# A change to a kernel

A Trainium2 kernel in Tile. Each change is traced through the code before it is run; then its result is given, and at the end why.

## The inputs

From the reference program:

~~~python
kernel_name = 'mk_sandwich_d2_jaxref_r8_bb7b89'
~~~

The reference program's inputs, by name, type and shape:

~~~text
L0_attn_hidden_states: float32 [4, 512, 256]
L0_attn_in_proj_w: float32 [4640, 256]
L0_attn_z_bias: float32 [256]
L0_attn_conv_w: float32 [4352, 4]
L0_attn_conv_b: float32 [4352]
L0_attn_D: float32 [32]
L0_attn_out_proj_w: float32 [256, 256]
L0_attn_norm1_w: float32 [256]
L0_attn_norm2_w: float32 [256]
L0_attn_gate_w: float32 [1024, 256]
L0_attn_up_w: float32 [1024, 256]
L0_attn_down_w: float32 [256, 1024]
L0_ffn_w_router: float32 [256, 8]
L0_ffn_w_fc: float32 [8, 256, 256]
L0_ffn_w_proj: float32 [8, 256, 256]
L1_attn_in_proj_w: float32 [512, 256]
L1_attn_gate_proj_w: float32 [512, 256]
L1_attn_out_proj_w: float32 [256, 512]
L1_attn_conv_weight: float32 [512, 4]
L1_attn_conv_bias: float32 [512]
L1_attn_dt_w: float32 [8, 64]
L1_attn_dt_b: float32 [8]
L1_attn_A_log: float32 [8, 64]
L1_attn_B: float32 [8, 64]
L1_attn_C: float32 [8, 64]
L1_attn_D: float32 [8, 64]
L1_ffn_gate: float32 [8, 256]
L1_ffn_expert_bias: float32 [8]
L1_ffn_w1: float32 [8, 128, 256]
L1_ffn_w2: float32 [8, 256, 128]
L1_ffn_w3: float32 [8, 128, 256]
L1_ffn_shared_w1: float32 [128, 256]
L1_ffn_shared_w2: float32 [256, 128]
L1_ffn_shared_w3: float32 [128, 256]
~~~

## The kernel

This version passes the check below. Lines that stand in the diff are not repeated here, as marked.

~~~python
from contextlib import ExitStack
import concourse.bass as bass
import concourse.tile as tile
from concourse import mybir
from concourse.masks import make_identity
from concourse._compat import with_exitstack
F32 = mybir.dt.float32
BF16 = mybir.dt.bfloat16
AF = mybir.ActivationFunctionType
ALU = mybir.AluOpType
AX = mybir.AxisListType
PSUM = bass.MemoryType.PSUM
B, L, DM = 4, 512, 256
P = 128
NC = L // P
# ... lines 16 to 22 stand in the diff
]
OFF, _o = {}, 0
for _n, _w in COLS:
    OFF[_n] = _o
    _o += _w
NCOL = _o
@with_exitstack
def tile_layers(
    ctx: ExitStack,
    tc: tile.TileContext,
    x_in: bass.AP,
    cols: bass.AP,
    w_in: bass.AP,
    w_out: bass.AP,
    w_gate: bass.AP,
    w_up: bass.AP,
    w_down: bass.AP,
    w_router: bass.AP,
    w_fc: bass.AP,
    w_proj: bass.AP,
    w1_in: bass.AP,
    w1_gate: bass.AP,
    w1_out: bass.AP,
    dt_w: bass.AP,
    dt_b: bass.AP,
    f_gate: bass.AP,
    f_bias: bass.AP,
    f_w1: bass.AP,
    f_w3: bass.AP,
    f_w2: bass.AP,
    s_w1: bass.AP,
    s_w3: bass.AP,
    s_w2: bass.AP,
    out: bass.AP,
):
# ... lines 58 to 67 stand in the diff
        xs.append(xt)
    nc.sync.dma_start(out=xs[0], in_=x_in[0].rearrange("(c p) d -> p c d", p=P))
    col = base.tile([P, NCOL], F32, tag="col", name="col")
    nc.sync.dma_start(out=col, in_=cols)
    def cv(name, i=0):
# ... lines 73 to 89 stand in the diff
        for c in range(NC):
            V.bn_stats(st[:, c, :], src[:, c, :])
            V.bn_aggr(mv[:, c, :], st[:, c, :])
        return mv
    def rsqrt(src, tag):
        ve = small.tile([P, NC], F32, tag=tag + "e", name=tag + "e")
        V.tensor_scalar_add(ve, src, EPS)
        r = small.tile([P, NC], F32, tag=tag, name=tag)
        G.tensor_tensor(r, ve, nhalf, ALU.pow)
        return r
    def norm_to(dst, src, mv, r, c):
        V.tensor_scalar(dst, src, mv[:, c, 0:1], r[:, c : c + 1], ALU.subtract, ALU.mult)
    def transposed(dst, tiles, scale=None):
        for k in range(2):
            p = ps("pj")
            for c in range(NC):
                T.transpose(p[:, c * P : (c + 1) * P], tiles[c][:, k * P : (k + 1) * P], ident)
            if scale is None:
                S.copy(dst[:, k, :], p)
            else:
                S.activation(dst[:, k, :], p, AF.Copy, scale=scale(k))
    def layernorm_T(pool, b):
        mv = stats(xs[b])
        r = rsqrt(mv[:, :, 1], "rs")
        xn = pool.tile([P, NC, DM], F32, tag="n4", name="xn", bufs=3)
        for c in range(NC):
            norm_to(xn[:, c, :], xs[b][:, c, :], mv, r, c)
        xT = pool.tile([P, 2, L], F32, tag="xT", name="xT", bufs=2)
        transposed(xT, [xn[:, c, :] for c in range(NC)])
        return xT
    def add_layernorm(pool, b, r_sb):
        mv = stats(r_sb)
        r = rsqrt(mv[:, :, 1], "rs")
        for c in range(NC):
            o = pool.tile([P, DM], F32, tag="lno", name="lno", bufs=2)
            norm_to(o, r_sb[:, c, :], mv, r, c)
            V.tensor_tensor(xs[b][:, c, :], xs[b][:, c, :], o, ALU.add)
    def conv(dst, p, w, bias):
        S.activation(dst, p, AF.Identity, bias=bias, scale=w(3))
        for s in (1, 2, 3):
            V.scalar_tensor_tensor(dst[:, s:], p[:, : L - s], w(3 - s), dst[:, s:], ALU.mult, ALU.add)
    def log1p_exp(pool, z_ps, shape, tag, bias=None):
        e = pool.tile(shape, F32, tag=tag + "e", name=tag + "e", bufs=1)
        if bias is None:
            S.activation(e, z_ps, AF.Abs)
        else:
            S.activation(e, z_ps, AF.Abs, bias=bias)
        S.activation(e, e, AF.Exp, scale=-1.0)
        u = pool.tile(shape, F32, tag=tag + "u", name=tag + "u", bufs=1)
        V.tensor_scalar_add(u, e, 1.0)
        d = pool.tile(shape, F32, tag=tag + "d", name=tag + "d", bufs=1)
        V.scalar_tensor_tensor(d, u, -1.0, e, ALU.add, ALU.subtract)
        S.activation(u, u, AF.Ln)
        V.tensor_tensor(u, u, d, ALU.subtract)
        return u
    def top1(l, pool, tag):
        shape = [P, NC, 8]
        m = pool.tile([P, NC], F32, tag=tag + "m", name=tag + "m")
        V.tensor_reduce(m, l, AX.X, ALU.max)
        r = pool.tile(shape, F32, tag=tag + "r", name=tag + "r")
        V.tensor_tensor(r, l, m.unsqueeze(2).to_broadcast(shape), ALU.is_equal)
        V.tensor_tensor(r, r, rev.unsqueeze(1).to_broadcast(shape), ALU.mult)
        q = pool.tile([P, NC], F32, tag=tag + "q", name=tag + "q")
        V.tensor_reduce(q, r, AX.X, ALU.max)
        V.tensor_tensor(r, r, q.unsqueeze(2).to_broadcast(shape), ALU.is_equal)
        return m, r
    def top2(l, pool):
        m1, o1 = top1(l, pool, "ta")
        l2 = pool.tile([P, NC, 8], F32, tag="tl", name="tl")
        V.scalar_tensor_tensor(l2, o1, -3e38, l, ALU.mult, ALU.add)
        m2, o2 = top1(l2, pool, "tb")
        return m1, o1, m2, o2
    def router(xT, w):
        p = ps("pj")
        lg = p[:, : NC * 8].rearrange("p (c e) -> p c e", e=8)
        for c in range(NC):
            for k in range(2):
                T.matmul(lg[:, c, :], xT[:, k, c * P : (c + 1) * P], w[:, k, :], start=(k == 0), stop=(k == 1))
        return lg
    def weights_T(wt, pool):
        p = ps("pj")
        for c in range(NC):
            T.transpose(p[:8, c * P : (c + 1) * P], wt[:, c, :], ident)
        wT = pool.tile([8, L], F32, tag="wT", name="wT", bufs=2)
        S.copy(wT, p[:8, :])
        return wT
    def rows(pt):
        return pt.rearrange("p (c d) -> p c d", d=DM)
    h1s = [base.tile([P, NC, DM], F32, tag=f"h{b}", name=f"h{b}") for b in range(B)]
    ffw = base.tile([P, 2, 1024], F32, tag="ffg", name="ffg")
    ffu = base.tile([P, 2, 1024], F32, tag="ffu", name="ffu")
    ffd = base.tile([P, 8, DM], F32, tag="ffd", name="ffd")
# ... lines 182 to 187 stand in the diff
        load_win(0, 512)
        load_win(4608, 4640)
        for b in range(1, B):
            nc.scalar.dma_start(out=xs[b], in_=x_in[b].rearrange("(c p) d -> p c d", p=P))
        for g in range(NG):
            load_win(512 + g * 256, 768 + g * 256)
            load_win(2560 + g * 256, 2816 + g * 256)
        wo = w0.tile([P, 2, DM], F32, tag="wo", name="wo")
        nc.sync.dma_start(out=wo, in_=w_out)
        nc.sync.dma_start(out=ffw, in_=w_gate)
        nc.sync.dma_start(out=ffu, in_=w_up)
        nc.sync.dma_start(out=ffd, in_=w_down)
        tri_u = w0.tile([P, P], F32, tag="tri_u", name="tri_u")
        G.memset(tri_u, 1.0)
        G.affine_select(out=tri_u, in_=tri_u, compare_op=ALU.is_ge, fill=0.0, base=0,
                        pattern=[[1, P]], channel_multiplier=-1)
        tri_s = w0.tile([P, P], F32, tag="tri_s", name="tri_s")
        G.memset(tri_s, 1.0)
        G.affine_select(out=tri_s, in_=tri_s, compare_op=ALU.is_gt, fill=0.0, base=0,
# ... lines 207 to 233 stand in the diff
            mv = stats(x)
            r = rsqrt(mv[:, :, 1], "rs")
            q = small.tile([P, NC], F32, tag="q", name="q")
            V.tensor_tensor(q, mv[:, :, 1], r, ALU.mult)
            V.tensor_tensor(q, q, r, ALU.mult)
            r2 = rsqrt(q, "rq")
            V.tensor_tensor(r2, r2, r, ALU.mult)
            us = []
            for c in range(NC):
                norm_to(h0[:, c, :], x[:, c, :], mv, r, c)
                u = wk.tile([P, DM], F32, tag="u", name="u", bufs=4)
                norm_to(u, x[:, c, :], mv, r2, c)
                us.append(u)
            uT = wk.tile([P, 2, L], F32, tag="uT", name="uT", bufs=2)
            transposed(uT, us, lambda k: cv("norm1", k))
            def proj(col0, n=P):
                p = ps("pj")
                for k in range(2):
                    T.matmul(p[:n, :], win[:, k, col0 : col0 + n], uT[:, k, :], start=(k == 0), stop=(k == 1))
                return p
            p = ps("pj")
            dt = p[:, : NC * NH].rearrange("p (c h) -> p c h", h=NH)
            for c in range(NC):
                for k in range(2):
# ... lines 258 to 295 stand in the diff
                conv(BT, proj(512 + pr * P), lambda t: cv("cw", m * 4 + t), cv("cb", m))
# ... lines 297 to 377 stand in the diff
                    c = c2 * 2 + i
                    for k in range(2):
                        T.matmul(p[:, i * DM : (i + 1) * DM], gT[:, k, c * P : (c + 1) * P], wo[:, k, :],
                                 start=(k == 0), stop=(k == 1))
                V.tensor_tensor(h0[:, c2 * 2 : c2 * 2 + 2, :], h0[:, c2 * 2 : c2 * 2 + 2, :], rows(p), ALU.add)
    def store(b):
# ... lines 384 to 393 stand in the diff
    w1i = weight(w1_in, "w1i")
    w1g = weight(w1_gate, "w1g")
    w1o = weight(w1_out, "w1o")
    dtw = weight(dt_w, "dtw")
    dtb = weight(dt_b, "dtb")
    fg = weight(f_gate, "fg")
    fb = weight(f_bias, "fb")
    fw1 = weight(f_w1, "fw1", BF16)
    fw3 = weight(f_w3, "fw3", BF16)
    fw2 = weight(f_w2, "fw2", BF16)
    sw1 = weight(s_w1, "sw1")
    sw3 = weight(s_w3, "sw3")
    sw2 = weight(s_w2, "sw2")
    for b in range(B):
        h1 = h1s[b]
        mv = stats(h1)
        q = small.tile([P, NC], F32, tag="q", name="q")
        V.tensor_tensor(q, mv[:, :, 0], mv[:, :, 0], ALU.mult)
        V.tensor_tensor(q, q, mv[:, :, 1], ALU.add)
        r = rsqrt(q, "rs")
        v = wk.tile([P, NC, DM], F32, tag="n4", name="v", bufs=3)
        for c in range(NC):
            V.tensor_scalar_mul(v[:, c, :], h1[:, c, :], r[:, c : c + 1])
        vT = wk.tile([P, 2, L], F32, tag="xT", name="vT", bufs=2)
        transposed(vT, [v[:, c, :] for c in range(NC)], lambda k: cv("norm2", k))
        hT = [wk.tile([P, 4, L], F32, tag="q8", name=f"hT{i}", bufs=3) for i in range(2)]
        for f in range(8):
            gp, up = ps("cb"), ps("df")
            for p, w in ((gp, ffw), (up, ffu)):
                for k in range(2):
                    T.matmul(p, w[:, k, f * P : (f + 1) * P], vT[:, k, :], start=(k == 0), stop=(k == 1))
            sg = wk.tile([P, L], F32, tag="s2", name="sg", bufs=3)
            S.activation(sg, gp, AF.Silu)
            V.tensor_tensor(hT[f // 4][:, f % 4, :], sg, up, ALU.mult)
        for c2 in range(2):
            p = ps("pj")
            for i in range(2):
                c = c2 * 2 + i
                for f in range(8):
                    T.matmul(p[:, i * DM : (i + 1) * DM], hT[f // 4][:, f % 4, c * P : (c + 1) * P], ffd[:, f, :],
                             start=(f == 0), stop=(f == 7))
            V.tensor_tensor(h1[:, c2 * 2 : c2 * 2 + 2, :], h1[:, c2 * 2 : c2 * 2 + 2, :], rows(p), ALU.add)
        add_layernorm(wk, b, h1)
    def route0(b):
        xT = layernorm_T(wk, b)
        lg = small.tile([P, NC, 8], F32, tag="lg", name="lg")
        V.tensor_copy(lg, router(xT, wr))
        m1, o1, m2, o2 = top2(lg, small)
        V.tensor_tensor(m2, m2, m1, ALU.subtract)
        e = small.tile([P, NC], F32, tag="e", name="e")
        S.activation(e, m2, AF.Exp)
        p1 = small.tile([P, NC], F32, tag="p1", name="p1")
        V.tensor_scalar_add(p1, e, 1.0)
        V.reciprocal(p1, p1)
        V.tensor_tensor(e, e, p1, ALU.mult)
        shape = [P, NC, 8]
        V.tensor_tensor(o1, o1, p1.unsqueeze(2).to_broadcast(shape), ALU.mult)
        V.tensor_tensor(o2, o2, e.unsqueeze(2).to_broadcast(shape), ALU.mult)
        V.tensor_tensor(o1, o1, o2, ALU.add)
        return xT, weights_T(o1, wk)
    nxt = route0(0)
    for b in range(B):
        xT, wT = nxt
        if b + 1 < B:
            nxt = route0(b + 1)
        acc = [ps("cb"), ps("cb"), ps("df"), ps("df")]
        pend = []
        def flush(n):
            while len(pend) > n:
                i, h = pend.pop(0)
                for c in range(NC):
                    T.matmul(acc[c][:, :DM], h[:, c * P : (c + 1) * P], pj[:, i // 2, i % 2, :],
                             start=(i == 0), stop=(i == 15))
        for e in range(8):
            wb = ps("y")
            T.matmul(wb, sel8[:, e, :], wT, start=True, stop=True)
            wbs = wk.tile([P, L], F32, tag="a2", name="wbs", bufs=2)
            S.copy(wbs, wb)
            for d in range(2):
                p = ps("pj")
                for k in range(2):
                    T.matmul(p, fc[:, e, k, d * P : (d + 1) * P], xT[:, k, :], start=(k == 0), stop=(k == 1))
                rl = wk.tile([P, L], F32, tag="s2", name="rl", bufs=3)
                S.activation(rl, p, AF.Relu)
                h = wk.tile([P, L], F32, tag="h", name="h", bufs=4)
                V.tensor_tensor(h, rl, wbs, ALU.mult)
                V.tensor_tensor(h, h, rl, ALU.mult)
                pend.append((e * 2 + d, h))
                flush(1)
        flush(0)
        rsb = wk.tile([P, NC, DM], F32, tag="n4", name="rsb", bufs=3)
        for c in range(NC):
            S.copy(rsb[:, c, :], acc[c][:, :DM])
        add_layernorm(wk, b, rsb)
    sel2 = w2.tile([8, 4, 2, 64], F32, tag="sel2", name="sel2")
    G.memset(sel2, 1.0)
    G.affine_select(out=sel2, in_=sel2, compare_op=ALU.is_equal, fill=0.0, base=0,
                    pattern=[[-2, 4], [-1, 2], [0, 64]], channel_multiplier=1)
    An = w2.tile([P, 4], F32, tag="An", name="An")
    S.activation(An, col[:, OFF["alog"] : OFF["alog"] + 4], AF.Exp)
    V.tensor_scalar_mul(An, An, -1.0)
    for b in range(B):
        xT = layernorm_T(wk, b)
        X = wk.tile([P, 4, L], F32, tag="q8", name="X", bufs=3)
        Gt = wk.tile([P, 4, L], F32, tag="q8", name="Gt", bufs=3)
        for m in range(4):
            p = ps("pj")
            for k in range(2):
                T.matmul(p, w1i[:, k, m * P : (m + 1) * P], xT[:, k, :], start=(k == 0), stop=(k == 1))
            cx = wk.tile([P, L], F32, tag="s2", name="cx", bufs=3)
            conv(cx, p, lambda t, m=m: cv("cw1", m * 4 + t), cv("cb1", m))
            S.activation(X[:, m, :], cx, AF.Silu)
        dp = ps("y")
        for m in range(4):
            T.matmul(dp[:8, :], dtw[:, m, :], X[:, m, :], start=(m == 0), stop=(m == 3))
        dts = wk.tile([8, L], F32, tag="dts", name="dts", bufs=1)
        l1p = log1p_exp(wk, dp[:8, :], [8, L], "sq", bias=dtb)
        V.tensor_scalar(dts, dp[:8, :], dtb, 0.0, ALU.add, ALU.max)
        V.tensor_tensor(dts, dts, l1p, ALU.add)
        for m in range(4):
            p = ps("pj")
            for k in range(2):
                T.matmul(p, w1g[:, k, m * P : (m + 1) * P], xT[:, k, :], start=(k == 0), stop=(k == 1))
            S.activation(Gt[:, m, :], p, AF.Sigmoid)
        cm = wk.tile([P, 4, L], F32, tag="q8", name="cm", bufs=3)
        for m in range(4):
            db = ps("cb")
            T.matmul(db, sel2[:, m, :, :].rearrange("p a c -> p (a c)"), dts, start=True, stop=True)
            a = wk.tile([P, L], F32, tag="a2", name="a", bufs=2)
            S.activation(a, db, AF.Exp, scale=An[:, m : m + 1])
            u = wk.tile([P, L], F32, tag="h", name="uu", bufs=4)
            V.scalar_tensor_tensor(u, db, cv("B1", m), X[:, m, :], ALU.mult, ALU.mult)
            s = wk.tile([P, L], F32, tag="h", name="ss", bufs=4)
            V.tensor_tensor_scan(s, a, u, 0.0, ALU.mult, ALU.add)
            t = wk.tile([P, L], F32, tag="h", name="t", bufs=4)
            S.activation(t, X[:, m, :], AF.Copy, scale=cv("D1", m))
            V.scalar_tensor_tensor(t, s, cv("C1", m), t, ALU.mult, ALU.add)
            G.tensor_tensor(cm[:, m, :], t, Gt[:, m, :], ALU.mult)
        rsb = wk.tile([P, NC, DM], F32, tag="n4", name="rsb", bufs=3)
        for c2 in range(2):
            p = ps("df")
            for i in range(2):
                c = c2 * 2 + i
                for m in range(4):
                    T.matmul(p[:, i * DM : (i + 1) * DM], cm[:, m, c * P : (c + 1) * P], w1o[:, m, :],
                             start=(m == 0), stop=(m == 3))
            S.copy(rsb[:, c2 * 2 : c2 * 2 + 2, :], rows(p))
        add_layernorm(wk, b, rsb)
    def route1(b):
        xT = layernorm_T(wk, b)
        sc = small.tile([P, NC, 8], F32, tag="lg", name="sg")
        S.activation(sc, router(xT, fg), AF.Sigmoid)
        sel = small.tile([P, NC, 8], F32, tag="sel", name="sel")
        V.tensor_tensor(sel, sc, fb.unsqueeze(1).to_broadcast([P, NC, 8]), ALU.add)
        _, o1, _, o2 = top2(sel, small)
        V.tensor_tensor(o1, o1, o2, ALU.add)
        V.tensor_tensor(o1, o1, sc, ALU.mult)
        return xT, weights_T(o1, wk)
    nxt = route1(0)
    for b in range(B):
        xT, wT = nxt
        if b + 1 < B:
            nxt = route1(b + 1)
        def gated(dst, w1, w3, rhs):
            gp, up = ps("cb"), ps("df")
            for p, w in ((gp, w1), (up, w3)):
                for k in range(2):
                    T.matmul(p, w[:, k, :], rhs[:, k, :], start=(k == 0), stop=(k == 1))
            sg = wk.tile([P, L], F32, tag="s2", name="sg", bufs=3)
            S.activation(sg, gp, AF.Silu)
            V.tensor_tensor(dst, sg, up, ALU.mult)
        hs = wk.tile([P, L], F32, tag="hs", name="hs")
        gated(hs, sw1, sw3, xT)
        he = wk.tile([P, 8, L], BF16, tag="q8", name="he", bufs=3)
        for e in range(8):
            wb = ps("y")
            T.matmul(wb, sel8[:, e, :], wT, start=True, stop=True)
            xb = wk.tile([P, 2, L], BF16, tag="xb", name="xb", bufs=2)
            V.tensor_tensor(xb, xT, wb.unsqueeze(1).to_broadcast([P, 2, L]), ALU.mult)
            gated(he[:, e, :], fw1[:, e, :, :], fw3[:, e, :, :], xb)
        rsb = wk.tile([P, NC, DM], F32, tag="n4", name="rsb", bufs=3)
        for c2 in range(2):
            p = ps("pj")
            for i in range(2):
                c = c2 * 2 + i
                o = p[:, i * DM : (i + 1) * DM]
                T.matmul(o, hs[:, c * P : (c + 1) * P], sw2, start=True, stop=False)
                for e in range(8):
                    T.matmul(o, he[:, e, c * P : (c + 1) * P], fw2[:, e, :], start=False, stop=(e == 7))
            S.copy(rsb[:, c2 * 2 : c2 * 2 + 2, :], rows(p))
        add_layernorm(wk, b, rsb)
        store(b)
def _arranged(i):
    import numpy as np
    def f(n):
        return np.asarray(i[n])
    def kt(w, k):
        return np.ascontiguousarray(w.reshape(k, P, -1).transpose(1, 0, 2))
# ... lines 592 to 604 stand in the diff
            cols(f(z + "A_log").reshape(-1)),
            cols(f(z + "B").reshape(-1)),
            cols(f(z + "C").reshape(-1)),
            cols(f(z + "D").reshape(-1)),
        ],
        axis=1,
    )
    dtw = f(z + "dt_w")
    placed = np.zeros((P, 4, 8), dtw.dtype)
    for h in range(8):
        r = (h % 2) * 64
        placed[r : r + 64, h // 2, h] = dtw[h]
    g = "L1_ffn_"
    per_expert = lambda w: np.ascontiguousarray(w.reshape(8, 2, P, -1).transpose(2, 0, 1, 3))
# ... lines 619 to 625 stand in the diff
        "w_down": kt(f(a + "down_w").T, 8),
        "w_router": kt(f("L0_ffn_w_router"), 2),
        "w_fc": per_expert(f("L0_ffn_w_fc")),
        "w_proj": per_expert(f("L0_ffn_w_proj")),
        "w1_in": kt(f(z + "in_proj_w").T, 2),
        "w1_gate": kt(f(z + "gate_proj_w").T, 2),
        "w1_out": kt(f(z + "out_proj_w").T, 4),
        "dt_w": placed,
        "dt_b": np.ascontiguousarray(f(z + "dt_b").reshape(8, 1)),
        "f_gate": kt(f(g + "gate").T, 2),
        "f_bias": np.ascontiguousarray(np.broadcast_to(f(g + "expert_bias"), (P, 8))),
        "f_w1": per_expert(f(g + "w1").transpose(0, 2, 1)),
        "f_w3": per_expert(f(g + "w3").transpose(0, 2, 1)),
        "f_w2": np.ascontiguousarray(f(g + "w2").transpose(2, 0, 1)),
        "s_w1": kt(f(g + "shared_w1").T, 2),
        "s_w3": kt(f(g + "shared_w3").T, 2),
        "s_w2": np.ascontiguousarray(f(g + "shared_w2").T),
    }
def kernel(**inputs):
    import numpy as _np
    import concourse.bacc as _bacc
    import concourse.tile as _tile
    from concourse import mybir as _mybir
    from concourse.bass_utils import run_bass_kernel_spmd as _run
    nc = _bacc.Bacc("TRN2", target_bir_lowering=False, num_devices=1)
    arrays, args = {}, []
    for name, a in _arranged(inputs).items():
        a = _np.ascontiguousarray(a)
        arrays[f"in_{name}_dram"] = a
        args.append(nc.dram_tensor(f"in_{name}_dram", a.shape, _mybir.dt.from_np(a.dtype), kind="ExternalInput").ap())
    o = nc.dram_tensor("out_0_dram", (B, L, DM), _mybir.dt.float32, kind="ExternalOutput").ap()
    with _tile.TileContext(nc) as tc:
        tile_layers(tc, *args, o)
    r = _run(nc, [arrays], core_ids=[0])
    return r.results[0]["out_0_dram"]
~~~

## The check

Each version is built for the chip and then run in the instruction-level simulator with its race detector on. The run must end, and the outputs must be finite and agree with the reference within bounds. A version can fail by a data race, a semaphore race, a deadlock, NaN or inf, wrong values, a read of memory that it has not written, or a refusal by the build. The simulator fills memory that was never written with NaN and refuses most reads of bytes that still belong to an earlier tile. Tile gives a tile its slot at its first write; tiles of one tag take their slots in the order in which the code first writes them, while other ready work may be reordered; a deadlock over slots is found when the kernel is built.

## Change 1, to the kernel above

~~~diff
--- before.py
+++ after.py
@@ -16,7 +16,6 @@
 NH = 32
 NG = 8
 EPS = 1e-5
-NEG = -1e30
 COLS = [
     ("norm1", 2), ("norm2", 2), ("zb", 2), ("cw", 34 * 4), ("cb", 34), ("D0", 2),
     ("cw1", 16), ("cb1", 4), ("alog", 4), ("B1", 4), ("C1", 4), ("D1", 4),
@@ -58,10 +57,12 @@
     nc = tc.nc
     V, S, G, T = nc.vector, nc.scalar, nc.gpsimd, nc.tensor
     base = ctx.enter_context(tc.tile_pool(name="base", bufs=1))
-    psum = ctx.enter_context(tc.tile_pool(name="psum", bufs=1, space=PSUM))
     small = ctx.enter_context(tc.tile_pool(name="small", bufs=2))
-    def ps(tag):
-        return psum.tile([P, 512], F32, tag=tag, name=f"ps_{tag}", bufs={"pj": 3, "cb": 2, "df": 2, "y": 1}[tag])
+    banks = [None]
+    held = {"pj": 3, "cb": 2, "df": 2, "y": 1}
+    def ps(tag, n=1):
+        bufs = 1 if n > 1 or tag in ("yA", "yB") else min(held[tag], 2 if banks[0].name == "psum0" else 9)
+        return banks[0].tile([P, n * 512], F32, tag=tag, name=f"ps_{tag}", bufs=bufs)
     xs = []
     for b in range(B):
         xt = base.tile([P, NC, DM], F32, tag=f"x{b}", name=f"x{b}")
@@ -73,17 +74,11 @@
         return col[:, OFF[name] + i : OFF[name] + i + 1]
     ident = base.tile([P, P], F32, tag="ident", name="ident")
     make_identity(nc, ident)
-    identb = base.tile([P, P], BF16, tag="identb", name="identb")
-    V.tensor_copy(identb, ident)
     nhalf = base.tile([P, NC], F32, tag="nhalf", name="nhalf")
     G.memset(nhalf, -0.5)
     rev = base.tile([P, 8], F32, tag="rev", name="rev")
     for i in range(8):
         G.memset(rev[:, i : i + 1], float(8 - i))
-    sel8 = base.tile([8, 8, P], F32, tag="sel8", name="sel8")
-    G.memset(sel8, 1.0)
-    G.affine_select(out=sel8, in_=sel8, compare_op=ALU.is_equal, fill=0.0, base=0,
-                    pattern=[[-1, 8], [0, P]], channel_multiplier=1)
     def stats(src):
         st = small.tile([P, NC, 6], F32, tag="st", name="st")
         mv = small.tile([P, NC, 2], F32, tag="mv", name="mv")
@@ -182,6 +177,7 @@
     with ExitStack() as c1:
         w0 = c1.enter_context(tc.tile_pool(name="w0", bufs=1))
         wk = c1.enter_context(tc.tile_pool(name="wk0", bufs=1))
+        banks[0] = c1.enter_context(tc.tile_pool(name="psum0", bufs=1, space=PSUM))
         win = w0.tile([P, 2, 4640], F32, tag="win", name="win")
         def load_win(a, z):
             nc.sync.dma_start(out=win[:, :, a:z], in_=w_in[:, :, a:z])
@@ -207,27 +203,36 @@
                         pattern=[[-1, P]], channel_multiplier=1)
         ones = w0.tile([P, P], F32, tag="ones", name="ones")
         G.memset(ones, 1.0)
-        maskb = w0.tile([P, 4, P], BF16, tag="maskb", name="maskb")
-        G.memset(maskb, 0.0)
-        G.affine_select(out=maskb, in_=maskb, compare_op=ALU.is_ge, fill=NEG, base=0,
-                        pattern=[[0, 4], [1, P]], channel_multiplier=-1)
-        bd = w0.tile([P, 2], F32, tag="bd", name="bd")
-        G.memset(bd, 0.0)
-        G.memset(bd[0:64, 0:1], 1.0)
-        G.memset(bd[64:128, 1:2], 1.0)
-        Ld = w0.tile([P, NC, P], F32, tag="Ld", name="Ld")
-        G.memset(Ld, 1.0)
-        G.affine_select(out=Ld, in_=Ld, compare_op=ALU.is_equal, fill=0.0, base=-32,
-                        pattern=[[-1, NC], [0, P]], channel_multiplier=1)
-        Rd = w0.tile([P, NH, P], F32, tag="Rd", name="Rd")
-        G.memset(Rd, -1.0)
-        G.affine_select(out=Rd, in_=Rd, compare_op=ALU.is_equal, fill=0.0, base=0,
-                        pattern=[[-1, NH], [0, P]], channel_multiplier=1)
-        ctz = []
-        for i in range(4):
-            z = w0.tile([P, 2, L], F32, tag=f"ctz{i}", name=f"ctz{i}")
+        bdm = w0.tile([P, 4, 8], F32, tag="bdm", name="bdm")
+        G.memset(bdm, 0.0)
+        for q in range(4):
+            e = q % 2
+            G.memset(bdm[e * 64 : (e + 1) * 64, q, :], 1.0)
+        St = w0.tile([P, 16, P], F32, tag="St", name="St")
+        G.memset(St, 1.0)
+        G.affine_select(out=St[0:64], in_=St[0:64], compare_op=ALU.is_equal, fill=0.0, base=0,
+                        pattern=[[-1, 16], [0, P]], channel_multiplier=1)
+        G.affine_select(out=St[64:128], in_=St[64:128], compare_op=ALU.is_equal, fill=0.0, base=-16,
+                        pattern=[[-1, 16], [0, P]], channel_multiplier=1)
+        alP = w0.tile([P, NC, 100], F32, tag="alP", name="alP")
+        G.memset(alP, 0.0)
+        for o in (32, 96):
+            for c in range(NC):
+                G.memset(alP[0:1, c, o + c : o + c + 1], -1.0)
+        selE = w0.tile([32, 2, P], F32, tag="selE", name="selE")
+        G.memset(selE, 1.0)
+        for k in range(2):
+            G.affine_select(out=selE[:, k, :], in_=selE[:, k, :], compare_op=ALU.is_equal, fill=0.0, base=-8 * k,
+                            pattern=[[-4, 2], [-16, 2], [-1, 4], [0, 8]], channel_multiplier=1)
+        xz = w0.tile([P, 2, NC, 4, 4, 32], F32, tag="xz", name="xz")
+        G.memset(xz, 0.0)
+        Hz = []
+        for m in range(4):
+            z = w0.tile([P, 3, 4, 32], F32, tag=f"Hz{m}", name=f"Hz{m}")
             G.memset(z, 0.0)
-            ctz.append(z)
+            Hz.append(z)
+        eA = w0.tile([P, 2, 4, 4, 8, 3], F32, tag="eA", name="eA")
+        G.memset(eA, 0.0)
         for b in range(B):
             x = xs[b]
             h0 = h1s[b]
@@ -258,38 +263,56 @@
                     T.matmul(dt[:, c, :], uT[:, k, c * P : (c + 1) * P], win[:, k, 4608:4640],
                              start=(k == 0), stop=(k == 1))
             l1p = log1p_exp(wk, p[:, : NC * NH], [P, NC * NH], "sp")
-            al = wk.tile([P, NC * NH], F32, tag="al", name="al", bufs=2)
-            V.tensor_scalar(al, p[:, : NC * NH], 0.0, -1.0, ALU.max, ALU.mult)
-            V.tensor_tensor(al, al, l1p, ALU.subtract)
+            al = wk.tile([P, NC, NH], F32, tag="al", name="al", bufs=1)
+            alf = al.rearrange("p c h -> p (c h)")
+            V.tensor_scalar(alf, p[:, : NC * NH], 0.0, -1.0, ALU.max, ALU.mult)
+            V.tensor_tensor(alf, alf, l1p, ALU.subtract)
+            for o in (0, 64):
+                for e in range(2):
+                    G.tensor_copy(alP[:, :, o + e * 16 : o + e * 16 + 16].rearrange("p c (a m) -> p c a m", m=4),
+                                  al.rearrange("p c (a e m) -> p c a e m", e=2, m=4)[:, :, :, e, :])
             p = ps("pj")
             for i, m in enumerate((tri_u, tri_s, ones)):
-                T.matmul(p[:, i * P : (i + 1) * P], m, al, start=True, stop=True)
-            ee = wk.tile([P, 3, NC, NH], F32, tag="ee", name="ee", bufs=2)
+                T.matmul(p[:, i * P : (i + 1) * P], m, alf, start=True, stop=True)
+            ee = wk.tile([P, 3, NC, NH], F32, tag="ee", name="ee", bufs=1)
             S.activation(ee.rearrange("p a c h -> p (a c h)"), p[:, : 3 * P], AF.Exp)
             p = ps("pj")
             for c in range(NC):
-                T.matmul(p[:NH, c * P : (c + 1) * P], al[:, c * NH : (c + 1) * NH], tri_u, start=True, stop=True)
-            V.tensor_copy(Ld[0:NH].rearrange("p c i -> p (c i)"), p[:NH, :])
-            for c in range(NC):
-                nc.sync.dma_start(out=Rd[32 + c : 33 + c, :, :], in_=Ld[0:NH, c, :])
+                T.matmul(p[:100, c * P : (c + 1) * P], alP[:, c, :], tri_u, start=True, stop=True)
+            Mv = wk.tile([P, L], F32, tag="Mv", name="Mv", bufs=2)
+            V.tensor_copy(Mv[:100], p[:100, :])
+            for o in (0, 64):
+                r0 = o + (o // 64) * 16
+                for c in range(NC):
+                    nc.sync.dma_start(out=St[o + 32 + c : o + 33 + c, :, :], in_=Mv[r0 : r0 + 16, c * P : (c + 1) * P])
+            for c in (1, 2):
+                for k in range(2):
+                    G.tensor_copy(eA[:, k, :, :, :, c].rearrange("p m q d -> p q m d"),
+                                  ee[:, 2, c, k * 16 : (k + 1) * 16].rearrange("p (q m) -> p q m", m=4)
+                                  .unsqueeze(3).to_broadcast([P, 4, 4, 8]))
+            ebT = wk.tile([P, 2, L], F32, tag="ebT", name="ebT", bufs=1)
+            for k in range(2):
+                p = ps("pj")
+                T.matmul(p, selE[:, k, :], Mv[0:32, :], start=True, stop=True)
+                S.activation(ebT[:, k, :], p, AF.Exp)
             zT = wk.tile([P, 2, L], F32, tag="zT", name="zT")
             for k in range(2):
                 p = proj(k * P)
                 S.activation(zT[:, k, :], p, AF.Silu, bias=cv("zb", k))
             xcT = wk.tile([P, 2, L], F32, tag="xcT", name="xcT")
-            xtok = wk.tile([P, NC, DM], F32, tag="xtok", name="xtok")
+            xd = wk.tile([P, 2, 3, 16, 8], F32, tag="xd", name="xd")
             for k in range(2):
                 p = proj(256 + k * P)
                 conv(xcT[:, k, :], p, lambda t, k=k: cv("cw", k * 4 + t), cv("cb", k))
                 p = ps("pj")
                 for c in range(NC):
                     T.transpose(p[:, c * P : (c + 1) * P], xcT[:, k, c * P : (c + 1) * P], ident)
-                S.copy(xtok[:, :, k * P : (k + 1) * P], p.rearrange("p (c d) -> p c d", d=P))
-            xd = wk.tile([P, 3 * NH, 8], F32, tag="xd", name="xd")
-            V.tensor_tensor(xd, xtok[:, 0:3, :].rearrange("p c (h e) -> p (c h) e", e=8),
-                            ee[:, 1, 0:3, :].rearrange("p c h -> p (c h)").unsqueeze(2).to_broadcast([P, 3 * NH, 8]),
-                            ALU.mult)
-            ysb = wk.tile([P, NC, DM], F32, tag="ysb", name="ysb")
+                V.tensor_tensor(xd[:, k], p[:, : 3 * P].rearrange("p (c h e) -> p c h e", h=16, e=8),
+                                ee[:, 1, 0:3, k * 16 : (k + 1) * 16].unsqueeze(3).to_broadcast([P, 3, 16, 8]),
+                                ALU.mult)
+                for m in range(4):
+                    S.copy(xz[:, k, :, :, m, m * 8 : (m + 1) * 8].rearrange("p c q d -> p (c q) d"),
+                           p.rearrange("p (a m d) -> p a m d", m=4, d=8)[:, :, m, :])
             def load_pair(pr):
                 BT = wk.tile([P, L], F32, tag="BT", name="BT", bufs=4)
                 m = 2 + pr
@@ -297,81 +320,67 @@
                 CT = wk.tile([P, L], F32, tag="CT", name="CT", bufs=4)
                 m2 = 18 + pr
                 conv(CT, proj(2560 + pr * P), lambda t: cv("cw", m2 * 4 + t), cv("cb", m2))
-                cz = ctz[pr % 4]
-                G.tensor_copy(cz[0:64, 0, :], CT[0:64, :])
-                G.tensor_copy(cz[64:128, 1, :], CT[64:128, :])
                 p = ps("pj")
                 for c in range(3):
                     T.transpose(p[:, c * P : (c + 1) * P], BT[:, c * P : (c + 1) * P], ident)
-                bt = wk.tile([P, 3, P], F32, tag="bt", name="bt", bufs=4)
+                bt = wk.tile([P, 3, P], F32, tag="bt", name="bt", bufs=3)
                 S.copy(bt.rearrange("p c d -> p (c d)"), p[:, : 3 * P])
-                return BT, CT, cz, bt
-            def scores(g, c, pairs):
-                df = ps("df")
-                T.matmul(df, Ld[:, c, :], Rd[:, g * 4 : g * 4 + 4, :].rearrange("p h i -> p (h i)"),
-                         start=True, stop=False)
-                T.matmul(df, identb, maskb.rearrange("p h i -> p (h i)"), start=False, stop=True)
-                cb = ps("cb")
-                for i, (BT, _, cz, _) in enumerate(pairs):
-                    T.matmul(cb[:, i * 256 : (i + 1) * 256].rearrange("p (e i) -> p e i", e=2),
-                             BT[:, c * P : (c + 1) * P], cz[:, :, c * P : (c + 1) * P], start=True, stop=True)
-                sc = wk.tile([P, 512], F32, tag="sc", name="sc", bufs=3)
+                return BT, CT, bt
+            def scores(pair, BT, CT):
+                df, cb = ps("df", 2), ps("cb", 2)
+                for e in range(2):
+                    T.matmul(df[:, e * L : (e + 1) * L], St[e * 64 : e * 64 + 36, pair, :],
+                             Mv[e * 64 : e * 64 + 36, :], start=True, stop=True)
+                for c in range(NC):
+                    for e in range(2):
+                        T.matmul(cb[:, e * L + c * P : e * L + (c + 1) * P],
+                                 BT[e * 64 : (e + 1) * 64, c * P : (c + 1) * P],
+                                 CT[e * 64 : (e + 1) * 64, c * P : (c + 1) * P], start=True, stop=True)
+                sc = wk.tile([P, 2 * L], F32, tag="sc", name="sc", bufs=3)
                 S.activation(sc, df, AF.Exp)
+                G.affine_select(out=sc, in_=sc, compare_op=ALU.is_ge, fill=0.0, base=0,
+                                pattern=[[0, 2 * NC], [1, P]], channel_multiplier=-1)
                 V.tensor_tensor(sc, sc, cb, ALU.mult)
                 return sc
-            def group(g, pairs):
+            def states(k, m, pairs):
                 p = ps("pj")
                 for c in range(3):
                     for i in range(2):
-                        o = (c * 2 + i) * 16
-                        T.matmul(p[:, o : o + 16], pairs[i][3][:, c, :],
-                                 xd[:, c * NH + g * 4 + i * 2 : c * NH + g * 4 + i * 2 + 2, :].rearrange("p h e -> p (h e)"),
+                        T.matmul(p[:, i * 48 : (i + 1) * 48].rearrange("p (e d c) -> p c e d", d=8, c=3)[:, c],
+                                 pairs[i][2][:, c, :],
+                                 xd[:, k, c].rearrange("p (i e m) d -> p i e m d", e=2, m=4)[:, i, :, m, :],
                                  start=True, stop=True)
-                H = wk.tile([P, 3, 32], F32, tag="H", name="H", bufs=2)
-                V.tensor_tensor(H.rearrange("p c (i e d) -> p (c i) e d", i=2, e=2),
-                                p[:, :96].rearrange("p (a e d) -> p a e d", a=6, e=2),
-                                bd.unsqueeze(1).unsqueeze(3).to_broadcast([P, 6, 2, 8]), ALU.mult)
-                for c in (1, 2):
-                    t = wk.tile([P, 32], F32, tag="Ht", name="Ht", bufs=2)
-                    V.tensor_tensor(t.rearrange("p (h d) -> p h d", d=8),
-                                    H[:, c - 1, :].rearrange("p (h d) -> p h d", d=8),
-                                    ee[:, 2, c, g * 4 : g * 4 + 4].unsqueeze(2).to_broadcast([P, 4, 8]), ALU.mult)
-                    V.tensor_tensor(H[:, c, :], H[:, c, :], t, ALU.add)
-                y = ps("y")
-                nxt = scores(g, 0, pairs)
-                for c in range(NC):
-                    sc = nxt
-                    if c + 1 < NC:
-                        nxt = scores(g, c + 1, pairs)
-                    if c > 0:
-                        for i in range(2):
-                            o = 128 + c * 32 + i * 16
-                            T.matmul(y[:, o : o + 16], pairs[i][1][:, c * P : (c + 1) * P],
-                                     H[:, c - 1, i * 16 : (i + 1) * 16], start=True, stop=True)
-                    for h in range(4):
-                        o = c * 32 + h * 8
-                        T.matmul(y[:, o : o + 8], sc[:, h * P : (h + 1) * P],
-                                 xtok[:, c, (g * 4 + h) * 8 : (g * 4 + h + 1) * 8], start=True, stop=True)
-                yi = wk.tile([P, 3, 4, 8], F32, tag="yi", name="yi", bufs=2)
-                V.tensor_tensor(yi, y[:, 160:256].rearrange("p (c h d) -> p c h d", c=3, h=4),
-                                ee[:, 0, 1:4, g * 4 : g * 4 + 4].unsqueeze(3).to_broadcast([P, 3, 4, 8]), ALU.mult)
-                S.copy(ysb[:, 0, g * 32 : (g + 1) * 32], y[:, 0:32])
-                V.tensor_tensor(ysb[:, 1:4, g * 32 : (g + 1) * 32],
-                                y[:, 32:128].rearrange("p (c d) -> p c d", c=3),
-                                yi.rearrange("p c h d -> p c (h d)"), ALU.add)
+                H = wk.tile([P, 4, 8, 3], F32, tag="H", name="H", bufs=2)
+                V.tensor_tensor_scan(H.rearrange("p q d c -> p (q d c)"),
+                                     eA[:, k, m].rearrange("p q d c -> p (q d c)"), p[:, :96], 0.0, ALU.mult, ALU.add)
+                V.tensor_tensor(Hz[m][:, :, :, m * 8 : (m + 1) * 8], H.rearrange("p q d c -> p c q d"),
+                                bdm.unsqueeze(1).to_broadcast([P, 3, 4, 8]), ALU.mult)
+            gT = wk.tile([P, 2, L], F32, tag="gT", name="gT")
+            order = [(k, m) for k in range(2) for m in range(4)]
             nxt = [load_pair(0), load_pair(1)]
-            for g in range(NG):
+            for g, (k, m) in enumerate(order):
                 cur = nxt
+                if m == 0:
+                    yA, yB = ps("yA"), ps("yB")
+                scs = [scores(k * 8 + i * 4 + m, cur[i][0], cur[i][1]) for i in range(2)]
+                states(k, m, cur)
                 if g + 1 < NG:
                     nxt = [load_pair(2 * g + 2), load_pair(2 * g + 3)]
-                group(g, cur)
-            gT = wk.tile([P, 2, L], F32, tag="xd", name="gT")
-            for k in range(2):
-                p = ps("pj")
                 for c in range(NC):
-                    T.transpose(p[:, c * P : (c + 1) * P], ysb[:, c, k * P : (k + 1) * P], ident)
-                V.scalar_tensor_tensor(gT[:, k, :], xcT[:, k, :], cv("D0", k), p, ALU.mult, ALU.add)
-                G.tensor_tensor(gT[:, k, :], gT[:, k, :], zT[:, k, :], ALU.mult)
+                    for q in range(4):
+                        T.matmul(yA[q * 32 : (q + 1) * 32, c * P : (c + 1) * P], xz[:, k, c, q, m, :],
+                                 scs[q // 2][:, (q % 2) * L + c * P : (q % 2) * L + (c + 1) * P],
+                                 start=(m == 0 and c == 0), stop=(m == 3 and c == 3), skip_group_check=True)
+                for c in range(1, NC):
+                    for q in range(4):
+                        T.matmul(yB[q * 32 : (q + 1) * 32, c * P : (c + 1) * P], Hz[m][:, c - 1, q, :],
+                                 cur[q // 2][1][:, c * P : (c + 1) * P],
+                                 start=(m == 0 and c == 1), stop=(m == 3 and c == 3), skip_group_check=True)
+                if m == 3:
+                    V.scalar_tensor_tensor(gT[:, k, :], xcT[:, k, :], cv("D0", k), yA, ALU.mult, ALU.add)
+                    V.tensor_tensor(ebT[:, k, P:], ebT[:, k, P:], yB[:, P:], ALU.mult)
+                    G.tensor_tensor(gT[:, k, P:], gT[:, k, P:], ebT[:, k, P:], ALU.add)
+                    G.tensor_tensor(gT[:, k, :], gT[:, k, :], zT[:, k, :], ALU.mult)
             for c2 in range(2):
                 p = ps("pj")
                 for i in range(2):
@@ -384,10 +393,15 @@
         nc.sync.dma_start(out=out[b].rearrange("(c p) d -> p c d", p=P), in_=xs[b])
     w2 = ctx.enter_context(tc.tile_pool(name="w2", bufs=1))
     wk = ctx.enter_context(tc.tile_pool(name="wk2", bufs=1))
+    banks[0] = ctx.enter_context(tc.tile_pool(name="psum", bufs=1, space=PSUM))
     def weight(src, tag, dt=F32):
         t = w2.tile(list(src.shape), dt, tag=tag, name=tag)
         (nc.sync if dt == F32 else nc.gpsimd).dma_start(out=t, in_=src)
         return t
+    sel8 = w2.tile([8, 8, P], F32, tag="sel8", name="sel8")
+    G.memset(sel8, 1.0)
+    G.affine_select(out=sel8, in_=sel8, compare_op=ALU.is_equal, fill=0.0, base=0,
+                    pattern=[[-1, 8], [0, P]], channel_multiplier=1)
     wr = weight(w_router, "wr")
     fc = weight(w_fc, "fc")
     pj = weight(w_proj, "pjw")
@@ -592,13 +606,17 @@
     def cols(v):
         return v.reshape(-1, P).T
     a, z = "L0_attn_", "L1_attn_"
+    o = np.arange(2048).reshape(2, 2, 2, 4, 64).transpose(0, 3, 1, 2, 4).reshape(-1)
+    o = np.concatenate([np.arange(256), 256 + o, 2304 + o])
+    w_in = f(a + "in_proj_w")
+    w_in = np.concatenate([w_in[:256], w_in[256:4608][o], w_in[4608:]])
     packed = np.concatenate(
         [
             cols(f(a + "norm1_w")),
             cols(f(a + "norm2_w")),
             cols(f(a + "z_bias")),
-            f(a + "conv_w").reshape(34, P, 4).transpose(1, 0, 2).reshape(P, 136),
-            cols(f(a + "conv_b")),
+            f(a + "conv_w")[o].reshape(34, P, 4).transpose(1, 0, 2).reshape(P, 136),
+            cols(f(a + "conv_b")[o]),
             cols(np.repeat(f(a + "D"), 8)),
             f(z + "conv_weight").reshape(4, P, 4).transpose(1, 0, 2).reshape(P, 16),
             cols(f(z + "conv_bias")),
@@ -619,7 +637,7 @@
     return {
         "x": f(a + "hidden_states"),
         "cols": np.ascontiguousarray(packed),
-        "w_in": kt(f(a + "in_proj_w").T, 2),
+        "w_in": kt(w_in.T, 2),
         "w_out": kt(f(a + "out_proj_w").T, 2),
         "w_gate": kt(f(a + "gate_w").T, 2),
         "w_up": kt(f(a + "up_w").T, 2),
~~~

### Trace

1. The diff, in order.
 - `NEG`, `identb` and base `sel8` go; `sel8` reappears in `w2`.
 - `ps` now picks its pool through `banks[0]`, with `psum0` inside `c1` and `psum` afterwards. Wide tiles `n=2` and tags `yA`, `yB` are new.
 - `maskb`, `bd`, `Ld`, `Rd`, `ctz` go. `bdm`, `St`, `alP`, `selE`, `xz`, `Hz`, `eA` come.
 - `al` is 3-D. `Mv`, `ebT` and the DMAs into `St` are new. `xd` is remade from PSUM; `xtok` and `ysb` go.
 - `scores`, `group` become `scores`, `states` and the `order` loop. `gT` gets its own tag.
 - Host side: `o` permutes rows of `w_in`, `conv_w`, `conv_b`.

2. PSUM banks. `psum0` has pj min(3,2)=2, df 1×2 banks, cb 1×2, yA 1, yB 1, which is 8 banks of 8. `held[tag]` is not evaluated for `yA` because the conditional takes 1 first. `psum` later has 3+2+2+1 = 8, opened after `c1` has closed. That `banks[0].name` exists on a pool is not shown in the print; nothing contradicts it.

3. SBUF in bytes per partition, printed tiles, small ones rounded to 32.
 - base: x 16384, h 16384, ff 24576, col 864, ident 512, nhalf 32, rev 32 = 58784.
 - small: about 2240.
 - w0: win 37120, wo 2048, tri/ones 1536, bdm 128, St 8192, alP 1600, selE 1024, xz 16384, Hz 6144, eA 3072 = 77248.
 - wk0: u 4096, uT 8192, sp* 1536, al 512, ee 1536, Mv 4096, ebT 4096, zT 4096, xcT 4096, xd 3072, BT 8192, CT 8192, bt 4608, sc 12288, H 768, gT 4096 = 73472.
 - The sum is 211744. The Trainium skill's SBUF page leaves about 208 KiB after the DMA scratch, so about 1,100 bytes remain. It fits, narrowly.

4. Head order. `al` splits as (a e m), so h = 8a+4e+m, and alP column e·16+4a+m. With a = 2k+i and q = 2i+e, h = 16k+4q+m. Host `o` reorders (k,i,e,m,n) to (k,m,i,e,n), so slot pair number is 2(4k+m)+i = 2g+i, which is what `load_pair(2 * g + 2)` reads in advance. First trip g=0: slots 0,1, heads 0,4 and 8,12. Middle g=5 (k=1,m=1): slots 10,11. Last g=7: slots 14,15. `conv_w` is indexed with the same `o` plus 256 leading rows, 4352 = 34·128 in all. Consistent.

5. `Mv` and `St`. Rows 0–31 of the matmul on `alP[:, c, :]` are cumulative sums; row 32+c is -1·tri_u[0,i] = -1 on chunk c and 0 elsewhere; 64–99 repeat this. `Mv[:100]` is written, and reads are 0:36, 64:100 and 0:32, all inside. `St[0:64]` has ones at p=j; `St[64:128]`, base -16, at local p=16+j, i.e. row 80+j, provided the channel counts from the slice start; the print cannot show that, but base -16 is written for it. DMA rows 32+c take Mv 0:16, rows 96+c take Mv 80:96. With pair j: df[s,t] = cum_t - cum_s. Does pair = k·8+i·4+m equal j = 4a+m? 4(2k+i)+m, yes.

6. Row tiles. e=0 (partitions 0–63) and e=1 (64–127) might write one bank together, which the Trainium skill's PSUM page makes a collision. Here `df[:, e * L : (e + 1) * L]` and the cb slices give each row tile its own bank of 512 fp32. Closed.

7. `yA`: four column tiles q at partitions 32q, each 32 wide, all K=128. `start=(m == 0 and c == 0)` fires for every q, clearing the whole bank in that quadrant. Then c=1 finds clear bits and overwrites; m=1..3 adds. At m=1, `xz[..., m, :]` is zero outside m·8..m·8+8, so other heads get +0. `yB` starts at c=1, and only `yB[:, P:]` is read, columns 128–511, all written. The last trip m=3,c=3 precedes the V reads, tracked by Tile. Sound.

8. States. The six matmuls write i·48+e·24+d·3+c, covering 96 columns; all start, none accumulates. The scan reads `eA` (SBUF) and `p` (one PSUM input). eA at c=0 is the memset zero, so each (q,d) run restarts; c=1,2 multiply by ee[2,c,16k+4q+m]. `bdm` zeros the wrong half of the partitions. Hz[m] columns outside m·8.. stay zero from the memset. The yB matmul for c uses Hz chunk c-1, as before. The factor exp(cum_t) now comes from `ebT`: selE picks p = 16e+8k+4i+m, the Mv row of that channel's head. Closed.

9. Slots. bt has 3: pairs 0,1 hold two, and `states` reads them before the next `load_pair` calls, so the fourth first-write waits on a read already in order. BT/CT have 4: two current, two next. sc has 3, two held. df/cb have one each: the second `scores` waits only on the first's exp and multiply. yA at k=1 waits on the gT read of k=0, issued earlier. The two pj tiles are released in sequence. No cycle.

10. GpSimd operands: alP, al, eA, ee, sc, gT, ebT, zT are all SBUF; yA, yB and cb go to V. `xd` and ebT·yB have one PSUM input each. Legal. Affine patterns on flat operands have matching counts: 2·4·128 = 1024, and 2·2·4·8 = 128.

11. Does dropping the mask before exp matter? Above the diagonal cum_t - cum_s is positive. With softplus near 0.69 a step and 127 steps it reaches about 88, the edge of fp32 exp, so `S.activation(sc, df, AF.Exp)` may give inf there. The next line, `G.affine_select(... compare_op=ALU.is_ge, fill=0.0 ...)`, keeps t-s ≥ 0 and replaces the rest with 0 before the multiply by cb. A replacement, unlike a product, leaves no 0·inf. Kept entries have exponent ≤ 0. The outputs stay finite; whether a passing inf in sc would itself be reported is not settled by the print. The dt magnitudes are also not printed.

12. Weighing. Indexing, banks, slots and accumulation close; space fits narrowly. The riskiest new access is the unmasked exp into `sc`, closed for the outputs by the affine_select ahead of the multiply; an intermediate inf is the main remaining doubt. Forecast: it should pass.

Verdict before the run: it passes the check (chance of passing: 63 in 100).

### Result

The version produced NaN or inf.

~~~text
NonfiniteError: dt.float32@ps_df_367_set:[[1024, 128], [1, 1024]]_acted has 125 nonfinite elements, 0.095367431640625%
~~~

## Trying a fix

Step 11 named this line and then closed it for the outputs only. The message counts 125 nonfinite elements of a 128 by 1024 `ps_df` operand after the activation: `S.activation(sc, df, AF.Exp)` overflows above the diagonal, before `G.affine_select` can replace them.

~~~diff
--- before.py
+++ after.py
@@ -338,5 +338,6 @@
                                  CT[e * 64 : (e + 1) * 64, c * P : (c + 1) * P], start=True, stop=True)
                 sc = wk.tile([P, 2 * L], F32, tag="sc", name="sc", bufs=3)
-                S.activation(sc, df, AF.Exp)
+                V.tensor_scalar(sc, df, -1.0, 0.0, ALU.mult, ALU.max)
+                S.activation(sc, sc, AF.Exp, scale=-1.0)
                 G.affine_select(out=sc, in_=sc, compare_op=ALU.is_ge, fill=0.0, base=0,
                                 pattern=[[0, 2 * NC], [1, P]], channel_multiplier=-1)
~~~

`sc` first holds max(-df, 0), so the exponent is never above 0 and exp lies between 0 and 1. Kept entries are unchanged except for a rounding excess at the diagonal; the others are still zeroed. No tile, slot or byte is added, and `df` is the only PSUM input. The new read spans two banks, as the activation's did. The risk left is a later fault that this stop hid, in the column tiles or `Hz`. Chance of passing: 85 in 100.

The patched version passed the check.

The run confirms that bounding the exponent before the exp removes the nonfinite elements and that no later fault was hidden; the patched version was not run on a chip. The patch cures the fault and keeps the change. It adds one Vector instruction per `scores` call, and the exp waits on it. The cause's "above the diagonal" is false: in `df[s,t]` the overflowing entries have s > t, below it.

## Why change 1 failed

The rule comes from the message: a nonfinite activation result is rejected where it is made, even if a later select discards it. Before the change, `T.matmul(df, identb, maskb...)` added `NEG` ahead of the exp, so masked entries gave 0 and kept exponents were at most 0.

On a chip (not run) the select would likely replace the inf before `V.tensor_tensor(sc, sc, cb, ALU.mult)`, so likely only the checker objects.

The trace in hindsight. Step 11 computed "about 88, the edge of fp32 exp" and quoted the right line, then closed it with "The outputs stay finite". The assumption was that only an inf reaching the output counts; step 12 kept the intermediate inf as a doubt. Step 11's "Above the diagonal" is false in the same way as the cause's: the positive differences have s > t. The printed check asks for finite outputs and also lists "NaN or inf" without saying where, and the run settled that an intermediate counts.

The value 0.69 is softplus at zero, so 127 such steps leave under one unit of margin. The inputs' magnitudes were not printed, but slightly larger steps are enough.

The byte totals of step 3 recount correctly, and the patched version adds no tile.

To carry over. When a mask moves from before an exp to after it, bound the exponent of any masked entries that can pass fp32's limit. Otherwise the exp result itself is nonfinite, and a check that inspects intermediates refuses it even though a later select discards it.
